# A change to a kernel

A Trainium2 kernel in Tile. Each change is traced through the code before it is run; then its result is given, and at the end why.

## The inputs

From the reference program:

~~~python
kernel_name = 'mk_decoder_postln_d1_seqx_r8_9e42a9'
~~~

The reference program's inputs, by name, type and shape:

~~~text
x: float32 [8, 128, 512]
ctx_4096: float32 [8, 128, 512]
L0_attn_scales_q: float32 [4, 4096]
L0_attn_scales_k: float32 [4, 1024]
L0_attn_scales_v: float32 [4, 1024]
L0_attn_scales_o: float32 [32, 512]
L0_attn_qw_q: int32 [512, 4096]
L0_attn_qw_k: int32 [512, 1024]
L0_attn_qw_v: int32 [512, 1024]
L0_attn_qw_o: int32 [4096, 512]
L0_xattn_Wq: float32 [512, 512]
L0_xattn_bq: float32 [512]
L0_xattn_Wk: float32 [512, 512]
L0_xattn_bk: float32 [512]
L0_xattn_Wv: float32 [512, 512]
L0_xattn_bv: float32 [512]
L0_ffn_weight: float32 [512, 512]
L0_ffn_lora_A: float32 [8, 512, 16]
L0_ffn_lora_B: float32 [8, 16, 512]
L0_ffn_gw1: float32 [32, 512]
L0_ffn_gb1: float32 [32]
L0_ffn_ln_gamma: float32 [32]
L0_ffn_ln_beta: float32 [32]
L0_ffn_gw2: float32 [8, 32]
L0_ffn_gb2: float32 [8]
~~~

## The kernel

This version passes the check below. Parts that the changes do not touch are left out, as marked.

~~~python
import math
from contextlib import ExitStack
import concourse.bass as bass
import concourse.tile as tile
from concourse import mybir
from concourse.bass import ts
from concourse.masks import make_causal_mask, make_identity
from concourse._compat import with_exitstack
F32 = mybir.dt.float32
F32R = mybir.dt.float32r
BF16 = mybir.dt.bfloat16
I32 = mybir.dt.int32
# ... lines 13 to 16 left out
P = 128
B, S, D = 8, 128, 512
N = B * S
KT = D // P
NH, NKV, HD = 32, 8, 128
REP = NH // NKV
COLS = (REP + 2) * HD
ZERO = 8.0
XH, XD = 16, 32
NE, R, TOPK = 8, 16, 2
GH = 4 * NE
FW = D + NE * R + GH
CAPACITY = int(3.0 * N / NE)
ALPHA = 1.0 / R
EPS = 1e-5
NEG = -1e30
HALF = 4
HN = HALF * S
LOAD = 10
# ... lines 36 to 41 stand in the diff
W_AT = (16, 17, 18, 23)
X_AT = (14, 15, 16, 17)
RAMP = 11
# ... lines 45 to 51 stand in the diff
SUM_ORDER = (0, 1, 2)
DIRECT = (6,)
FACTORS_AT = (1, 2)
WEIGH0_ON = 'vvgg'
WEIGH1_ON = 'vvgg'
LADD_AT = 4
GSUM_ON = 'g'
AV_SEQ = 'LAHXfNEJBWWhhGffKkfkMPWW'
GATES = ((0, 4, 'av'), (4, 2, 'sc'), (6, 1, 'po'), (7, 1, 'tr'))
# ... lines 61 to 63 left out
EVACUATE_ON = 'a'
LAST = (4, 5, 3, 0, 1, 2, 6, 7)
AGAIN = ((0, 'po'), (1, 'av'), (2, 'tr'))
END_SEQ = 'XefNPgfoTEfhGfOTfchusCfwppUUsFFfwpFDrFDfUrFDrFDFDFDDD'
SOFT_ON = 'v'
LOW_TURNS = ((0, 4, 'tr'), (4, 4, 'av'))
SPREADS = ((4, 2, 'v'), (0, 4, 'v'), (6, 2, 'g'))
WEIGHT_TURNS = ((0, 2, 'po'), (2, 4, 'av'), (6, 2, 'tr'))
# ... lines 72 to 78 stand in the diff
D_EXP = 3
D_NORM = 6
# ... lines 81 to 93 stand in the diff
S_EXP = 3
S_NORM = 7
# ... lines 96 to 105 stand in the diff
DELAYS = {
    "pl": (S_PL, D_PL),
    "cl": (S_CL, D_CL),
    "exp": (S_EXP, D_EXP),
    "norm": (S_NORM, D_NORM),
# ... lines 111 to 133 stand in the diff
def decoder_kernel(ctx: ExitStack, tc: tile.TileContext, a: dict, out: bass.AP):
    nc = tc.nc
    const = ctx.enter_context(tc.tile_pool(name="const", bufs=1))
    stat = ctx.enter_context(tc.tile_pool(name="stat", bufs=4))
    banks = ctx.enter_context(tc.tile_pool(name="banks", bufs=1, space=PSUM))
    def bank(tag, name, shape=(P, 512)):
        return banks.tile(
            list(shape), F32, tag=tag, name=name, bufs=BANKS[tag]
        )
    def pool(name, side="left", bufs=1):
        cm = tc.tile_pool(name=name, bufs=bufs, side=side)
        return cm, cm.__enter__()
    def close(cm):
# ... lines 147 to 162 stand in the diff
    def split(hi, lo, src, lo_engine=None):
        nc.scalar.copy(hi, src)
        (lo_engine or nc.vector).tensor_tensor(lo, src, f32(hi), ALU.subtract)
    def split2(hi, lo, src, n=1):
        nc.scalar.copy(hi, src)
        later(n, lambda: nc.vector.tensor_tensor(lo, src, f32(hi), ALU.subtract))
    def statistics(x, name, wait=0, aggregations=None, eps=None):
        st = stat.tile([P, 6], F32, tag="bn", name=f"bn_{name}")
# ... lines 171 to 173 left out
        def epsilon(engine):
            engine.tensor_scalar(rstd[:], mv[:, 1:2], EPS, None, ALU.add)
# ... lines 176 to 185 left out
        else:
            aggregations.append(aggregate)
        if aggregations is None:
            later(wait, power)
        else:
            aggregations.append(power)
        return mv, rstd
    def normalised(x, name):
# ... lines 194 to 198 left out
        nc.vector.tensor_scalar(rstd[:], mv[:, 1:2], EPS, None, ALU.add)
        nc.gpsimd.tensor_tensor(rstd[:], rstd[:], minus_half[:], ALU.pow)
        nmr = stat.tile([P, 1], F32, tag="nmr", name=f"nmr_{name}")
        nc.gpsimd.tensor_scalar(nmr[:], mv[:, 0:1], rstd[:], -1.0, ALU.mult, ALU.mult)
        return lambda: nc.scalar.activation(x, x, AF.Identity, scale=rstd[:], bias=nmr[:])
    def layernorm(dst, t, tag, wait=0):
        mv, rstd = statistics(acc[:, t, :], f"{tag}{t}", wait)
        return lambda: nc.vector.tensor_scalar(dst, acc[:, t, :], mv[:, 0:1], rstd[:], ALU.subtract, ALU.mult)
    delayed, slot, starting, instance = [], [0], [True], {}
    def later(n, f, projects=False):
        if slot[0] == 0 or n == 0:
            return f()
        delayed.append((slot[0] + n, f, projects))
    def delay(name):
        return DELAYS[name][0 if starting[0] else 1]
    def engine(name):
        n = instance[name] = instance.get(name, -1) + 1
        first = FIRST_ON[name]
        return nc.vector if (first[n] if n < len(first) else THEN_ON[name]) == "v" else nc.gpsimd
    def tick():
        slot[0] += 1
        due = sorted((d for d in delayed if d[0] <= slot[0]), key=lambda d: d[0])
        delayed[:] = [d for d in delayed if d[0] > slot[0]]
        for d in due:
            d[1]()
    def flush(of=(False, True)):
# ... lines 225 to 228 left out
    att_cm, att = pool("att")
    proj_cm, proj = pool("proj", "right")
    xp_cm, xp = pool("xp", "right")
    xh = xp.tile([P, KT, N], F32R, name="xh")
    xl = xp.tile([P, KT, N], F32R, name="xl")
    def load_qkv(g, w, kt):
        raw = proj.tile([P, COLS], I32, tag="raw", name=f"raw{g}_{kt}", bufs=3)
        nc.sync.dma_start(raw[:], a["qkv"][g, kt])
# ... lines 237 to 252 stand in the diff
        def whole(kt):
            if kt == 0:
                parts.append(bank("proj", f"ps{n}"))
            for i, (y, x) in enumerate(((w[:, kt, ts(j, HD)], xh), (w0_low(j)[:, kt, :], xh), (w[:, kt, ts(j, HD)], xl))):
                nc.tensor.matmul(
                    parts[0][:], y, x[:, kt, ts(hf, HN)], start=(kt == 0 and i == 0), stop=(kt == KT - 1 and i == 2)
                )
            if kt == KT - 1:
                nc.scalar.copy(dst, parts[0][:])
# ... lines 262 to 265 left out
        def group(kt):
            ps = bank("proj", f"ps{n}_{kt}")
            for i, x in enumerate((xh, xl)):
                nc.tensor.matmul(
                    ps[:], w[:, kt, ts(j, HD)], x[:, kt, ts(hf, HN)], start=(i == 0), stop=(i == 1)
                )
            sc = scales[:, g, j, kt : kt + 1]
            if kt == 0:
                p = proj.tile([P, HN], F32, tag="part", name=f"part{n}", bufs=4)
                nc.scalar.activation(p[:], ps[:], AF.Copy, scale=sc)
                parts.append(p)
            else:
                to = dst if kt == KT - 1 else parts[0][:]
                nc.vector.scalar_tensor_tensor(to, ps[:], sc, parts[0][:], ALU.mult, ALU.add)
# ... lines 280 to 282 left out
    def table(x):
        return x.unsqueeze(1).to_broadcast([P, HALF, S])
    def seqs(x):
        return x.rearrange("p (b s) -> p b s", b=HALF)
    def roped(g, hf, w, j, dst, m):
        n = f"{g}_{hf}_{j}"
        h = HD // 2
        x = proj.tile([P, HN], F32, tag="x", name=f"x{n}", bufs=3)
        def rope():
            sw = proj.tile([P, HN], F32, tag="sw", name=f"sw{n}", bufs=3)
            nc.sync.dma_start(sw[0:h], x[h:P])
            nc.sync.dma_start(sw[h:P], x[0:h])
            t = proj.tile([P, HN], F32, tag="t", name=f"t{n}", bufs=2)
            later(delay("cos"), lambda: engine("cos").tensor_tensor(seqs(t[:]), seqs(x[:]), table(cos_t[m]), ALU.mult), True)
# ... lines 297 to 322 stand in the diff
        for r in range(REP):
            nc.tensor.matmul(sc[:, r, :], t["q"][:, r, ts(j, S)], t["k"][:, ts(j, S)], start=True, stop=True)
        nmx = stat.tile([P, REP], F32, tag="nmx", name=f"nmx{n}")
        p = att.tile([P, REP, S], F32, tag="p", name=f"p{n}", bufs=LEAD + 1)
        for r in range(REP):
            nc.vector.tensor_tensor_reduce(
                out=p[:, r, :], in0=sc[:, r, :], in1=causal[:], scale=-1.0, scalar=3e38,
                op0=ALU.add, op1=ALU.min, accum_out=nmx[:, r : r + 1],
            )
        den = stat.tile([P, REP], F32, tag="den", name=f"den{n}")
        rden = stat.tile([P, REP], F32, tag="rden", name=f"rden{n}")
        def exponentials():
            for r in range(REP):
                nc.scalar.activation(
                    p[:, r, :], p[:, r, :], AF.Exp, scale=-1.0, bias=nmx[:, r : r + 1],
                    accum_out=den[:, r : r + 1],
                )
        def normalise():
            nc.vector.reciprocal(rden[:], den[:])
            nc.gpsimd.tensor_tensor(p[:], p[:], rden[:].unsqueeze(2).to_broadcast([P, REP, S]), ALU.mult)
        later(delay("exp"), exponentials)
        later(delay("norm"), normalise)
        return p
    def attention_turn(g, b, p):
        n = f"{g}_{b}"
# ... lines 348 to 393 stand in the diff
    def load_x(hf, k):
# ... lines 395 to 401 stand in the diff
    PIECES = [(slice(2 * i, 2 * i + 2), REP - 1, 2) for i in range(2)]
# ... lines 403 to 409 stand in the diff
        c = slice(j * HD, (j + m) * HD)
        nc.sync.dma_start(wraw[:, kts, c], wview[0][:, kts, c])
    def piece(x, n):
        return x.rearrange("p (k c) -> p k c", c=PIECES[n][2] * HD)
    def spread(n, tag):
        ps = bank(tag, f"spread{n}")[:, : sizes[n]]
        nc.tensor.matmul(ps, one_row, spread_w0[:1, starts[n] : starts[n + 1]], start=True, stop=True)
        return piece(ps, n)
    def load_spread(n0, n1):
        c = slice(starts[n0], starts[n1])
        nc.sync.dma_start(spread_w0[:, c], a["scales_first"][0, c].partition_broadcast(P))
    def scale_w0(n, scs):
        kts, j, m = PIECES[n]
        c = slice(j * HD, (j + m) * HD)
        x = piece(proj.tile([P, HN], F32, tag="part", name=f"scaled{n}", bufs=4)[:, : sizes[n]], n)
        nc.vector.scalar_tensor_tensor(x, wraw[:, kts, c], ZERO, scs, ALU.subtract, ALU.mult)
        nc.scalar.copy(w[:, kts, c], x)
        e = nc.vector if W0_ON[n] == "v" else nc.gpsimd
        if j + m <= REP:
            e.tensor_tensor(w0_q[:, kts, c], x, f32(w[:, kts, c]), ALU.subtract)
        else:
            for i in range(m):
                ci = slice(i * HD, (i + 1) * HD)
                e.tensor_tensor(w0_low(j + i)[:, kts, :], x[:, :, ci], f32(w[:, kts, ts(j + i, HD)]), ALU.subtract)
# ... lines 434 to 441 left out
    causal32 = proj.tile([P, P], F32, tag="x", name="causal32", bufs=3)
    make_causal_mask(nc, causal32, NEG)
    nc.vector.tensor_copy(causal[:], causal32[:])
    gw2 = const.tile([GH + 1, NE], F32, name="gw2")
    xb = {m: const.tile([P, KT], F32, name=f"xb{m}") for m in "kq"}
    rows = {"gb1": const.tile([P, GH], F32, name="row_gb1")}
    columns = {m: const.tile([GH, 1], F32, name=f"column_{m}") for m in ("gamma", "beta")}
    def load_small():
        nc.sync.dma_start(gw2[:], a["gw2T"])
        for m in "kq":
            nc.sync.dma_start(xb[m][:], a[f"b{m}T"])
        for m in columns:
            nc.sync.dma_start(columns[m][:], a[m])
# ... lines 455 to 477 stand in the diff
        bv_raw = att.tile([P, HN], F32, tag="k", name="bv_raw", bufs=2)[:2, :]
        nc.sync.dma_start(bv_raw, a["bv"].partition_broadcast(2))
        bias = kv.tile([2, D], F32R, name="bv_rows")
        both = kv.tile([2, P], F32R, name="both_rows")
        xk["cm"], work = pool("xwork", "right")
        c = xk["c"] = {
            m: [work.tile([P, HALF, KT, S], F32R, tag=f"c{m}{hf}", name=f"ctx{m}{hf}") for hf in range(2)] for m in "hl"
        }
        w = xk["w"]
        def bias_rows():
            nc.scalar.activation(both[:], ident[:2, :], AF.Copy, bias=1.0, scale=0.0)
            nc.scalar.copy(bias[:], bv_raw)
            nc.vector.tensor_tensor(bv_raw, bv_raw, f32(bias[:]), ALU.subtract)
            nc.vector.tensor_scalar(bias[:], f32(bias[:]), ident[:2, 0:1], None, ALU.mult)
            nc.vector.scalar_tensor_tensor(bias[:], bv_raw, ident[:2, 1:2], f32(bias[:]), ALU.mult, ALU.add)
        def context(hf, n):
            for kt in range(KT):
                x = (
                    c["h"][hf][:, :, kt, :],
                    c["l"][hf][:, :, kt, :],
                    seqs(xk[f"ctx{hf}"][:, kt, :]),
                    nc.gpsimd if kt % 2 else nc.vector,
                )
                later(n + 3 * kt, lambda x=x: split(*x))
        def keys(hf, o):
            half_c = {m: x[hf].rearrange("p b k s -> p k b s") for m, x in c.items()}
            def dst():
                if len(xk["kT"]) == hf:
                    xk["kT"].append(kv.tile([P, KT, HN], F32, tag=f"kT{hf}", name=f"xkT{hf}"))
                return xk["kT"][hf][:, o, :]
            return x_projection(dst, "k", w["k"], half_c, hf, o)
        def vals(t):
            bk = []
            hf, j = divmod(t, HALF)
            def part(kt):
                if kt == 0:
                    bk.append(bank("proj", f"pxv{t}"))
                for i, (x, y) in enumerate((("h", "h"), ("h", "l"), ("l", "h"))):
                    nc.tensor.matmul(
                        bk[0][:], c[x][hf][:, j, kt, :], w["v"][y][:, kt, :], start=(kt == 0 and i == 0), stop=False
                    )
                if kt == KT - 1:
                    nc.tensor.matmul(bk[0][:], both[:], bias[:], start=False, stop=True)
                    nc.scalar.copy(values_of(t), bk[0][:])
# ... lines 522 to 528 stand in the diff
                late.extend(keys(hf, o))
        for t in range(B):
            values_late.extend(vals(t))
        xk["work"], xk["kv"], xk["v"] = work, kv, []
# ... lines 533 to 539 stand in the diff
        bk = []
        def part(kt):
            if kt == 0:
                bk.append(bank("proj", f"px{m}{hf}_{o}"))
            ps = seqs(bk[0]) if m == "k" else bk[0]
            for i, (p, y) in enumerate((("h", "h"), ("h", "l"), ("l", "h"))):
                nc.tensor.matmul(
                    ps[:],
                    w[p][:, kt, ts(o, P)],
                    x[y][:, kt],
                    start=(kt == 0 and i == 0),
                    stop=(kt == KT - 1 and i == 2),
                )
            if kt == KT - 1:
                nc.scalar.activation(dst(), bk[0][:], AF.Identity, bias=xb[m][:, o : o + 1])
        return [lambda kt=kt: part(kt) for kt in range(KT)]
    qkv_w, o_w, halves = {0: w}, {0: wo}, {}
    def half(h):
        g, hf = divmod(h, 2)
        if g not in o_w:
            o_w[g] = new_o(g)
        return projections(g, hf, qkv_w[g], o_w[g])
    ctx.enter_context(tc.manual_schedule(engines=ORDERED))
    slot[0] = 1
    halves[0], units = half(0)
    probs = {}
    load_spread(last, last + 1)
    load_w0(last)
    load_x(1, 0)
    load_x(1, 1)
    scs = [spread(n, ("sc", "tr")[n]) for n in range(2)]
    scs += [piece(spread_w0[:, starts[n] : starts[n + 1]], n) for n in range(2, len(PIECES))]
    for n in range(2):
        scale_w0(n, scs[n])
    for kt in range(KT):
        split_x(0, kt)
    for i in range(2 * KT):
        units.pop(0)()
        tick()
        if i in W0_AT:
# ... lines 580 to 585 stand in the diff
    for i, u in enumerate(units, KT):
        tick()
# ... lines 588 to 594 stand in the diff
            b = PROBS_AT.index(i)
            probs[b] = attention_probs(0, b, halves[0])
        u()
        tick()
    units = more
    assert len(units) <= RAMP + WINDOW[3]
    turned, outs = {}, []
    steps = NKV * B
    def at(s):
        g, b = divmod(s, B)
        return g, b, halves[s // HALF]
    for s in range(steps):
        g, b, t = at(s)
        if s == STARTING:
            starting[0] = False
        w = (s + LEAD) % HALF
        if w == 0:
            h = (s + LEAD) // HALF + 1
            if h < 2 * NKV:
# ... lines 614 to 634 stand in the diff
        b0 = HALF - LEAD
        if b0 <= b < b0 + KT and g + 2 < NKV:
            if b == b0:
                qkv_w[g + 2] = new_qkv(g + 2)
            load_qkv(g + 2, qkv_w[g + 2], b - b0)
# ... lines 640 to 646 stand in the diff
            tick()
            if what == "p":
                done += 1
                n = len(now) * done // slots - len(now) * (done - 1) // slots
                start = len(now) * (done - 1) // slots
                for u in now[start : start + n]:
                    u()
            elif what == "T":
                turned[s] = attention_turn(g, b, probs.pop(s))
            elif what == "A":
# ... lines 657 to 668 stand in the diff
    e2_cm, e2 = pool("e2")
    xq_cm, xq = pool("xq")
    xr_cm, xr = pool("xr", "right")
    x1 = [
# ... lines 673 to 679 stand in the diff
        nc.sync.dma_start(raw[:], a["WqT"][ts(kt, P), :])
        return lambda: split(wq["h"][:, kt, :], wq["l"][:, kt, :], raw[:], nc.gpsimd)
    turn_n = [0]
    def other_bank(name, shape=(P, 512)):
        turn_n[0] += 1
        return bank(("sc", "tr", "av", "po")[turn_n[0] % 4], name, shape)
    def transposed(tr, t):
        for kt in range(KT):
            nc.tensor.transpose(tr[:, kt, :], acc[:, t, ts(kt, P)], ident[:])
        return tr
    wq_loads = []
    for t in range(B):
        n = VALUES_FIRST * (t + 1) // B - VALUES_FIRST * t // B
# ... lines 693 to 695 left out
        if wq_loads:
            wq_loads.pop(0)()
        if t < KT:
            wq_loads.append(load_wq(t))
        tr = transposed(other_bank(f"tr_x1{t}", (P, KT, S)), t)
        hf, c = t // HALF, ts(t % HALF, S)
        split(x1[hf]["h"][:, :, c], x1[hf]["l"][:, :, c], tr[:])
# ... lines 703 to 707 left out
    def scores_of(c):
        k = c // 4
        if k not in quads:
            memory = {4: (e2, "x1h"), 5: (e2, "x1l"), 6: (xk["work"], "cl0"), 7: (xk["work"], "cl1")}
            if k in memory:
                pl, tag = memory[k]
                quads[k] = pl.tile([P, 4, HALF, S], F32, tag=tag, name=f"E{k}")
            else:
                quads[k] = ep.tile([P, 4, HALF, S], F32, tag=f"E{k}", name=f"E{k}")
# ... lines 717 to 721 left out
    SIZES = (4,) * EARLY + LATE_GROUPS
    FIRST = [sum(SIZES[:i]) for i in range(GROUPS + 1)]
# ... lines 724 to 727 left out
    tops, lsum, sums, added, order, at_end = {}, [], {}, {}, list(SUM_ORDER), []
# ... lines 729 to 734 left out
    def add_up():
        while order and order[0] in sums:
            k = order[0]
            n, terms = sums[k]
# ... lines 739 to 777 left out
    def close_group(gi):
        c0, n = FIRST[gi], SIZES[gi]
        early, last = gi < EARLY, gi == GROUPS - 1
        direct = gi in DIRECT
        part = None if direct else ep.tile([P, HALF, S], F32, tag="part", name=f"part{gi}", bufs=1)
# ... lines 783 to 787 left out
        def add(i):
# ... lines 789 to 804 left out
        at = max(soft[1], soft[2])
# ... lines 806 to 841 left out
        for _ in range(POPS if chunk(hf, m, rg) >= 2 * XH - 4 else 1):
# ... lines 843 to 860 left out
    for hf in range(2):
# ... lines 862 to 879 left out
    fw = xk["work"].tile([P, KT, D], F32, tag="xwvh", name="fw")
    fg = fwp.tile([P, KT, FW - D], F32, name="fg")
    lb = fwp.tile([P, D], F32, name="lb")
    for kt in range(KT):
# ... lines 884 to 886 left out
    for kt in range(KT):
# ... lines 888 to 890 left out
    def open_ffn():
        nonlocal fp, tmp, h, hT, onehot, chosen, top, pr, rank, ones, orders, weights, earlier, minus_one
        cm, fp = pool("f")
        shared = xk["work"].tile([P, 2, B, S], F32, tag="ch1", name="tmp_hT")
# ... lines 895 to 909 left out
        weights = fp.tile([P, TOPK, B, NE], F32, name="weights")
# ... lines 911 to 918 left out
        of, other = (rank[:].unsqueeze(i).to_broadcast([P, NE, NE]) for i in (2, 1))
# ... lines 920 to 924 left out
    total = ep.tile([P, HALF, S], F32, tag="part", name="total", bufs=1)[:, : 1 + LATE, :]
# ... lines 926 to 931 left out
        hf, j = divmod(b, HALF)
# ... lines 933 to 939 left out
    def turn_x2(t):
        tr = transposed(bank("tr", f"tr_x2{t}", (P, KT, S)), t)
        x2f[t] = fp.tile([P, KT, S], F32, tag="x2f", name=f"x2f{t}", bufs=3)
        nc.scalar.copy(x2f[t][:], tr[:])
    def gate_in(t):
        ps = bank("av", f"pg{t}", (P, FW - D))
        for kt in range(KT):
# ... lines 947 to 952 left out
    def main_product(t, tag):
        def part(kt):
            if t not in outp:
                outp[t] = bank(tag, f"pf{t}")
            nc.tensor.matmul(
                outp[t][:], x2f[t][:, kt, :], fw[:, kt, :], start=(kt == 0), stop=False, skip_group_check=True
            )
        return [lambda kt=kt: part(kt) for kt in range(KT)]
    def gate_turn(t, n, tag):
        tr = bank(tag, f"trh{t}", (P, 4, S))
# ... lines 963 to 972 left out
    def gate_top(t, n, pg):
# ... lines 974 to 977 left out
        def choose(k):
            gates = second[:] if k else pg[:]
            oh, largest = onehot[:, k, t : t + n, :], top[:, k, t : t + n]
# ... lines 981 to 1001 left out
        def values():
            both = second[:]
            (nc.gpsimd if SOFT_ON == "g" else nc.vector).tensor_tensor(
                both, onehot[:, :, t, :], rank_tiles[0][:, 0].unsqueeze(1).to_broadcast([P, TOPK, NE]), ALU.mult
            )
            nc.vector.tensor_reduce(top[:, :, t], both, AX.X, ALU.add)
# ... lines 1008 to 1013 left out
    def gate_softmax(t, n):
        p0, p1 = (pr[:, k, t : t + n] for k in range(TOPK))
        engine = nc.gpsimd if t and SOFT_ON == "g" else nc.vector
# ... lines 1017 to 1038 left out
    def engine_of(m, on=WEIGH_ON):
# ... lines 1040 to 1047 left out
    x2f, apply, norm, fill, avs, pg = {}, {}, {}, [], {}, {}
    def cross_values(i):
        av = bank("sc", f"xav{i}", (P, KT, S))
        hf, j = divmod(i, HALF)
# ... lines 1052 to 1061 left out
        avs[i] = fwp.tile([P, KT, S], F32, tag="raw", name=f"avs{i}", bufs=KT)
        nc.scalar.copy(avs[i][:], av[:])
    def cross_residual(i):
        tr = bank("po", f"tr_av{i}", (P, KT, S))
        for m in range(KT):
            nc.tensor.transpose(tr[:, m, :], avs[i][:, m, :], ident[:])
        res = acc[:, i, :].rearrange("p (d h) -> p d h", h=XH)
        nc.vector.tensor_tensor(
            res, res, tr[:].rearrange("p m (g d) -> p d m g", g=4).rearrange("p d m g -> p d (m g)"), ALU.add
        )
        apply[i] = normalised(acc[:, i, :], f"x{i}")
    def evacuate(t):
        if EVACUATE_ON == "a":
            nc.scalar.copy(acc[:, t, :], outp.pop(t)[:])
        else:
            nc.vector.tensor_copy(acc[:, t, :], outp.pop(t)[:])
    def gate(k, what):
# ... lines 1079 to 1081 left out
        elif what == "H":
            pg[k] = gate_top(t, n, gate_out(t, n, tag))
        else:
            pg[k].pop(0)()
    def step(what, i, state):
        if what == "L" and i - 1 in apply:
            apply.pop(i - 1)()
        elif what == "W" and i + 2 < B:
            m = state["w"] = state.get("w", -1) + 1
            weigh(i + 2, m, engine_of(m))
        elif what == "A" and i < B:
            cross_values(i)
        elif what == "B" and i < B:
            cross_residual(i)
        elif what == "X" and i:
            turn_x2(i - 1)
        elif what == "P" and i:
            norm[i - 1] = gate_in(i - 1)
        elif what == "N" and norm:
            norm.pop(min(norm))()
        elif (what == "G" and i == GATE_IN) or (what in "Hh" and i == GATE_IN + 1):
            gate(0, what)
        elif what == "M" and i == B - 1:
            apply.pop(i)()
        elif what == "k" and i == B - 1:
            gate(1, "h")
        elif what in "JK" and i == B - 1:
            gate(1, "GH"["JK".index(what)])
        elif what == "E" and i in EVACUATE:
            evacuate(EVACUATE.index(i))
        elif what == "f" and fill:
            fill.pop(0)()
    for i in range(B):
        state = {}
        for what in AV_SEQ:
            step(what, i, state)
# ... lines 1118 to 1124 stand in the diff
    allowed = fp.tile([P, TOPK, NE], F32, name="allowed")
    counts = []
    def count():
        if not counts:
            gate(3, "h")
            counts.append(bank("tr", "pcount", (P, TOPK, NE)))
            nc.tensor.matmul(counts[0][:], ones[:], earlier[:], start=True, stop=False)
            for t in range(LATE_SOFT, B - 1):
                nc.tensor.matmul(counts[0][:], ones[:], onehot[:, :, t, :], start=False, stop=False)
            return
        pc, t = counts[0], B - 1
        nc.tensor.matmul(pc[:], ones[:], onehot[:, :, t, :], start=False, stop=True)
        nc.vector.tensor_scalar(allowed[:], pc[:], float(CAPACITY), ALPHA, ALU.is_le, ALU.mult)
    def weight(t, n):
        nc.vector.tensor_tensor(
            weights[:, :, t : t + n, :],
            chosen[:, :, t : t + n, :],
            allowed[:].unsqueeze(2).to_broadcast([P, TOPK, n, NE]),
            ALU.mult,
        )
    def spread_weight(t, n, on):
        x, y = (weights[:, k, t : t + n, :].unsqueeze(3).to_broadcast([P, n, NE, R]) for k in range(TOPK))
        (nc.gpsimd if on == "g" else nc.vector).tensor_tensor(spread_out[:, t : t + n], x, y, ALU.add)
    def turn_low(n, size, tag):
        tr = bank(tag, f"trt{n}", (P, size, S))
        for i in range(size):
            nc.tensor.transpose(tr[:, i, :], tmp[:, LAST[n + i], :], ident[:])
        nc.scalar.copy(lows[:, n : n + size, :], tr[:])
    def turn_weight(n, size, tag):
        tr = bank(tag, f"trw{n}", (P, size, S))
        for i in range(size):
            nc.tensor.transpose(tr[:, i, :], shared_low[:, 1, LAST[n + i], :], ident[:])
        nc.vector.tensor_tensor(allowed_low[:, n : n + size, :], lows[:, n : n + size, :], tr[:], ALU.mult)
    def again(t, tag):
        outp[t] = bank(tag, f"pa{t}")
        nc.tensor.matmul(outp[t][:], ident[:], acc[:, t, :], start=True, stop=False, skip_group_check=True)
    def finish(n):
        t = LAST[n]
        whole = t in outp
        ps = outp[t] if whole else bank("tr", f"pl{t}")
        nc.tensor.matmul(ps[:], allowed_low[:, n, :], lb[:], start=not whole, stop=True, skip_group_check=True)
        y = ps[:]
        if not whole:
            y = acc[:, t, :]
            nc.vector.tensor_tensor(y, y, ps[:], ALU.add)
        mine = []
        mv, rstd = statistics(y, f"f{t}", aggregations=mine, eps=nc.vector if n >= B - 2 else None)
        while aggregations:
            aggregations.pop(0)()
        if n % 3 == 0:
            o = fp.tile([P, D], F32, tag="x2f", name=f"o{t}", bufs=3)
        else:
            o = fwp.tile([P, D], F32, tag="raw", name=f"o{t}", bufs=KT)
# ... lines 1178 to 1196 left out
    ends, before, aggregations = list(range(B)), [], []
    for what in END_SEQ:
# ... lines 1199 to 1214 left out
        elif what in "go":
# ... lines 1216 to 1218 left out
        elif what in "eE":
# ... lines 1220 to 1222 left out
        elif what in "cC":
# ... lines 1224 to 1234 left out
        elif what == "U":
            weight_turns.pop(0)()
        elif what in "FQ":
            while LAST[ends[0]] == 7 and fill:
                fill.pop(0)()
            if more:
                assert LAST[ends[0]] not in [t for t, _ in AGAIN] or LAST[ends[0]] in outp
            before.append(finish(ends.pop(0)))
            while what == "F" and aggregations:
                aggregations.pop(0)()
        elif what == "D":
            while len(before) == 1 and aggregations:
                aggregations.pop(0)()
            before.pop(0)()
# ... lines 1249 to 1251 left out
    close(xk["cm"])
    close(xk["kvcm"])
    close(e2_cm)
def kernel(**inputs):
# ... lines 1256 to 1259 left out
    def flatT(x):
        return x.reshape(-1, x.shape[-1]).T
    inv_freq = (1.0 / np.float32(10000.0) ** (np.arange(0, HD, 2, dtype=np.float32) / np.float32(HD))).astype(
# ... lines 1263 to 1265 left out
    cos, sin = np.cos(freqs), np.sin(freqs)
    cos, sin = np.concatenate([cos, cos]), np.concatenate([-sin, sin])
    scale = np.float32(1.0 / math.sqrt(HD))
    def by_head(x, heads):
        x = x.reshape(-1, P, NKV, heads * HD)
        return x.transpose(2, 0, 1, 3)
    def scales_by_head(x, heads):
        return x.reshape(KT, NKV, heads, HD).transpose(3, 1, 2, 0)
    def first_scales():
        q, k, v = (i[f"L0_attn_scales_{m}"][:, : n * HD] for m, n in (("q", REP), ("k", 1), ("v", 1)))
        early = np.concatenate([q[:, (REP - 1) * HD :], k], axis=1)
        return np.concatenate([x.reshape(-1) for x in (early, q[:, : (REP - 1) * HD], v)])[None]
    laid_out = {
        "x": i["x"],
        "xT": flatT(i["x"]),
        "ctxT": flatT(i["ctx_4096"]),
        "tables": np.stack([cos, cos * scale, sin, sin * scale], axis=1),
        "qkv": np.concatenate(
            [by_head(i[f"L0_attn_qw_{m}"], n) for m, n in (("q", REP), ("k", 1), ("v", 1))], axis=3
        ),
        "scales_first": first_scales(),
        "scales_qkv": np.concatenate(
# ... lines 1288 to 1294 stand in the diff
        "bqT": i["L0_xattn_bq"].reshape(KT, P).T,
        "bkT": i["L0_xattn_bk"].reshape(KT, P).T,
        "bv": i["L0_xattn_bv"],
        "fw": np.concatenate(
            [
                i["L0_ffn_weight"].T,
                i["L0_ffn_lora_A"].transpose(1, 0, 2).reshape(D, NE * R),
                i["L0_ffn_gw1"].T,
# ... lines 1303 to 1305 left out
        "loraB": i["L0_ffn_lora_B"].reshape(NE * R, D),
# ... lines 1307 to 1317 left out
    out = nc.dram_tensor("out", (B, S, D), F32, kind="ExternalOutput").ap()
# ... lines 1319 to 1322 left out
~~~

## The check

Each version is built for the chip and then run in the instruction-level simulator with its race detector on. The run must end, and the outputs must be finite and agree with the reference within bounds. A version can fail by a data race, a semaphore race, a deadlock, NaN or inf, wrong values, a read of memory that it has not written, or a refusal by the build. The simulator fills memory that was never written with NaN and refuses most reads of bytes that still belong to an earlier tile. Tile gives a tile its slot at its first write; tiles of one tag take their slots in the order in which the code first writes them, while other ready work may be reordered; a deadlock over slots is found when the kernel is built. The race detector takes semaphore waits and drains, with what follows from them, as order. Queue order serves between TensorE's matmuls and transposes, except in the row-tile case below; on another engine it does not order a compute instruction's write after an earlier compute instruction's read, whatever the distance. It also counts as data races, when nothing orders them, two engines on one PSUM bank and 32-partition quadrant, reads included; two matmuls from different row tiles of one tiling mode into one bank and quadrant; and two Pool instructions in which different Q7 cores both read or both write the same 16 partitions, the cores being counted from each operand's start partition. A wait on an engine's compute instruction covers its earlier compute instructions. Most reads of SBUF or PSUM bytes last written under another tensor's name are refused, padding included.

## Change 1, to the kernel above

~~~diff
--- before.py
+++ after.py
@@ -36,6 +36,8 @@
 OTHERS = {mybir.EngineType.DVE, mybir.EngineType.Activation, mybir.EngineType.Pool}
 ORDERED = OTHERS | {mybir.EngineType.PE}
 LEAD = 2
+LATE_UNITS = 4
+ATT_END = 'OOKOOXKOOXKOOXKOOXKOOKOOKOOKKKKKXKXKXKXK'
 PROBS_AT = (24, 28)
 AHEAD = 12
 O_AT = (11, 13, 23, 25)
@@ -45,7 +47,7 @@
 XL_ON = 'gvgv'
 VALUES_FIRST = 12
 VALUES_AT = (3, 3, 3, 3, 3, 3, 2)
-SCORE_BANKS = ('sc', 'tr', 'av', 'po', 'proj', 'proj')
+SCORE_BANKS = ('sc', 'tr', 'av', 'po', 'out', 'proj')
 EARLY_AT = 8
 POPS = 2
 LATE_GROUPS = (4, 4)
@@ -72,7 +74,10 @@
 APPLY_ON = 'ppppppav'
 WEIGH_ON = 'vvgg'
 FIRST_WEIGHED = (2, 0, 3, 1)
-SEQUENCE = 'TppApOVpOpOp'
+SEQUENCE = 'TpOpApOVpOpOp'
+OUT_LANES = ('po', 'out')
+END_LANES = ('po', 'out', 'sc', 'av')
+TINY = 1e-25
 WINDOW = (8, 7, 6, 3)
 D_PL = 2
 D_CL = 3
@@ -81,13 +86,11 @@
 D_COS = 4
 D_SIN = 10
 D_Q = 10
-D_ACC = 0
+D_OUT = 1
 D_STAT = 3
 D_POW = 3
 D_APPLY = 8
 D_W = 6
-D_OH = 3
-D_OL = 6
 D_VT = 6
 S_PL = 3
 S_CL = 5
@@ -96,10 +99,8 @@
 S_COS = 3
 S_SIN = 10
 S_Q = 10
-S_ACC = 0
+S_OUT = 1
 S_W = 6
-S_OH = 3
-S_OL = 8
 S_VT = 6
 S_LOAD = 11
 STARTING = 1
@@ -111,23 +112,20 @@
     "cos": (S_COS, D_COS),
     "sin": (S_SIN, D_SIN),
     "q": (S_Q, D_Q),
-    "acc": (S_ACC, D_ACC),
+    "out": (S_OUT, D_OUT),
     "w": (S_W, D_W),
-    "oh": (S_OH, D_OH),
-    "ol": (S_OL, D_OL),
     "vt": (S_VT, D_VT),
     "load": (S_LOAD, LOAD),
 }
 FC = 'vvvvvvvvvv'
 FQ = 'vgggvggggv'
 FS = 'gvvvvvvvvv'
-FO = 'gggg'
 W0_ON = 'ggvgvgv'
 W0_AT = (1, 2, 3, 6, 7)
 XL0_ON = 'vvvg'
-FIRST_ON = {"cos": FC, "q": FQ, "sin": FS, "ol": FO}
-THEN_ON = {"cos": "v", "q": "g", "sin": "g", "ol": "g"}
-BANKS = {"proj": 4, "sc": 1, "tr": 1, "av": 1, "po": 1}
+FIRST_ON = {"cos": FC, "q": FQ, "sin": FS}
+THEN_ON = {"cos": "v", "q": "g", "sin": "g"}
+BANKS = {"proj": 3, "out": 1, "sc": 1, "tr": 1, "av": 1, "po": 1}
 def f32(ap):
     return ap.bitcast(F32)
 @with_exitstack
@@ -147,16 +145,18 @@
         cm.__exit__(None, None, None)
     ident = const.tile([P, P], F32, name="ident")
     make_identity(nc, ident)
-    acc = const.tile([P, B, D], F32, name="acc")
+    accT = const.tile([P, KT, N], F32, name="accT")
+    acc = None
     first = stat.tile([P, 1], F32, tag="first", name="first", bufs=1)
     causal = const.tile([P, P], BF16, name="causal")
     tables = const.tile([P, 4, S], F32, name="tables")
     cos_t = {m: tables[:, i, :] for i, m in enumerate("kq")}
     sin_t = {m: tables[:, 2 + i, :] for i, m in enumerate("kq")}
     scales = const.tile([P, NKV, REP + 2, KT], F32, name="scales")
+    ratios = const.tile([P, KT, NH], F32, name="ratios")
     minus_half = const.tile([P, 1], F32, name="minus_half")
     nc.gpsimd.memset(minus_half[:], -0.5)
-    row0 = acc[0:1].rearrange("p b d -> p (b d)")
+    row0 = accT[0:1].rearrange("p k n -> p (k n)")
     one_row = row0[:, KT * COLS : KT * COLS + P]
     nc.gpsimd.memset(one_row, 1.0)
     nc.scalar.activation(first[:], minus_half[:], AF.Exp)
@@ -237,16 +237,10 @@
         for i in range(2):
             c = ts(i, COLS // 2)
             later(delay("load") + delay("w") * i, lambda c=c: nc.scalar.activation(w[:, kt, c], raw[:, c], AF.Copy, bias=-ZERO), True)
-    def load_o(g, woh, wol, i):
+    def load_o(g, wo, i):
         raw = proj.tile([P, D], I32, tag="oraw", name=f"oraw{g}_{i}", bufs=2)
-        sc = proj.tile([P, D], F32, tag="osc", name=f"osc{g}_{i}", bufs=2)
         nc.sync.dma_start(raw[:], a["qw_o"][ts(g * REP + i, P), :])
-        nc.sync.dma_start(sc[:], a["scales_o"][g * REP + i, :].partition_broadcast(P))
-        w = proj.tile([P, D], F32, tag="ow", name=f"ow{g}_{i}", bufs=2)
-        hi, lo = woh[:, i, :], wol[:, i, :]
-        later(delay("load"), lambda: nc.vector.scalar_tensor_tensor(w[:], raw[:], ZERO, sc[:], ALU.subtract, ALU.mult), True)
-        later(delay("load") + delay("oh"), lambda: nc.scalar.copy(hi, w[:]), True)
-        later(delay("load") + delay("ol"), lambda: engine("ol").tensor_tensor(lo, w[:], f32(hi), ALU.subtract), True)
+        later(delay("load"), lambda: nc.scalar.activation(wo[:, i, :], raw[:], AF.Copy, bias=-ZERO), True)
     def projection(g, hf, w, j, dst, then=None):
         n = f"{g}_{hf}_{j}"
         parts = []
@@ -297,26 +291,25 @@
             later(delay("sin"), lambda: engine("sin").tensor_tensor(seqs(sw[:]), seqs(sw[:]), table(sin_t[m]), ALU.mult), True)
             later(delay("q"), lambda: engine("q").tensor_tensor(dst, t[:], sw[:], ALU.add), True)
         return projection(g, hf, w, j, x[:], rope)
-    def values(g, hf, w, vh, vl):
+    def values(g, hf, w, v):
         n = f"{g}_{hf}"
         x = proj.tile([P, HN], F32, tag="x", name=f"xv{n}", bufs=3)
         def turn():
             tr = bank("tr", f"trv{n}", (P, HALF, HD))
             for t in range(HALF):
                 nc.tensor.transpose(tr[:, t, :], x[:, ts(t, S)], ident[:])
-            split2(vh[:], vl[:], tr[:])
+            nc.scalar.copy(v[:], tr[:])
         return projection(g, hf, w, REP + 1, x[:], lambda: later(delay("vt"), turn, True))
-    def projections(g, hf, w, wo):
+    def projections(g, hf, w):
         n = f"{g}_{hf}"
         q = att.tile([P, REP, HN], F32, tag="q", name=f"q{n}", bufs=2)
         k = att.tile([P, HN], F32, tag="k", name=f"k{n}", bufs=2)
-        vh = att.tile([P, HALF, HD], F32R, tag="vh", name=f"vh{n}", bufs=2)
-        vl = att.tile([P, HALF, HD], F32R, tag="vl", name=f"vl{n}", bufs=2)
+        v = att.tile([P, HALF, HD], F32, tag="v", name=f"v{n}", bufs=2)
         units = roped(g, hf, w, REP, k[:], "k")
         for r in (REP - 1, *range(REP - 1)):
             units += roped(g, hf, w, r, q[:, r, :], "q")
-        units += values(g, hf, w, vh, vl)
-        return {"q": q, "k": k, "vh": vh, "vl": vl, "wo": wo}, units
+        units += values(g, hf, w, v)
+        return {"q": q, "k": k, "v": v}, units
     def attention_probs(g, b, t):
         j, n = b % HALF, f"{g}_{b}"
         sc = bank("sc", f"sc{n}", (P, REP, S))
@@ -348,46 +341,67 @@
         tr = bank("tr", f"tr{n}", (P, REP, S))
         for r in range(REP):
             nc.tensor.transpose(tr[:, r, :], p[:, r, :], ident[:])
-        ph = att.tile([P, REP, S], F32R, tag="ph", name=f"ph{n}", bufs=2)
-        pl = att.tile([P, REP, S], F32R, tag="pl", name=f"pl{n}", bufs=2)
-        split2(ph[:], pl[:], tr[:], delay("pl"))
-        return ph, pl
-    def attention_values(g, b, t, ph, pl):
+        pt = att.tile([P, REP, S], F32, tag="pt", name=f"pt{n}", bufs=2)
+        nc.scalar.copy(pt[:], tr[:])
+        return pt
+    def attention_values(g, b, t, pt):
         j, n = b % HALF, f"{g}_{b}"
         av = bank("av", f"av{n}", (P, REP, S))
-        terms = ((t["vh"], ph), (t["vl"], ph), (t["vh"], pl))
-        for i, (v, pt) in enumerate(terms):
-            nc.tensor.matmul(av[:], v[:, j, :], pt[:], start=(i == 0), stop=(i == 2))
-        ch = att.tile([P, REP, S], F32R, tag="ch", name=f"ch{n}", bufs=2)
-        cl = att.tile([P, REP, S], F32R, tag="cl", name=f"cl{n}", bufs=2)
-        split2(ch[:], cl[:], av[:], delay("cl"))
-        return ch, cl
-    def attention_out(g, b, t, ch, cl):
-        woh, wol = t["wo"]
-        po = []
-        def part(i, c, w):
-            if i == 0:
-                po.append(bank("po", f"po{g}_{b}"))
-            for r in range(REP):
+        nc.tensor.matmul(av[:], t["v"][:, j, :], pt[:], start=True, stop=True)
+        if j == 0:
+            for m in "hl":
+                t["c" + m] = att.tile([P, REP, HN], F32R, tag="c" + m, name=f"c{m}{n}", bufs=2)
+        split2(t["ch"][:, :, ts(j, S)], t["cl"][:, :, ts(j, S)], av[:], delay("cl"))
+    def scale_ratios():
+        sign, inverse = (proj.tile([P, KT, NH], F32, name=f"ratio{m}") for m in range(2))
+        nc.vector.tensor_scalar(sign[:], ratios[:], 0.0, 2.0, ALU.is_ge, ALU.mult)
+        nc.vector.tensor_scalar(sign[:], sign[:], -1.0, None, ALU.add)
+        nc.vector.tensor_tensor(ratios[:], ratios[:], sign[:], ALU.mult)
+        nc.vector.scalar_tensor_tensor(ratios[:], ratios[:], TINY, sign[:], ALU.max, ALU.mult)
+        nc.vector.reciprocal(inverse[:], ratios[:])
+        r, i = (x[:].rearrange("p k (g r) -> p k g r", r=REP) for x in (ratios, inverse))
+        for k in range(KT):
+            nc.vector.tensor_tensor(r[:, k, :, : REP - 1], r[:, k, :, : REP - 1], i[:, k, :, 1:], ALU.mult)
+    def attention_out(g, hf, t, lanes):
+        sums = {}
+        def part(c, r):
+            if r == 0:
+                sums[c] = bank(lanes[c % len(lanes)], f"po{g}_{hf}_{c}")
+            ps = sums[c]
+            for i, m in enumerate("hl"):
                 nc.tensor.matmul(
-                    po[0][:], c[:, r, :], w[:, r, :], start=(r == 0 and i == 0), stop=(r == REP - 1 and i == 2)
+                    ps[:], o_w[g][:, r, ts(c, P)], t["c" + m][:, r, :],
+                    start=(r == 0 and i == 0), stop=(i == 1), skip_group_check=True,
                 )
-            if i == 2:
-                later(delay("acc"), lambda: nc.vector.tensor_tensor(acc[:, b, :], acc[:, b, :], po[0][:], ALU.add))
-                if g == NKV - 1:
-                    n = delay("acc") + D_STAT
-                    def normalise():
-                        later(D_APPLY, layernorm(acc[:, b, :], b, "a", D_POW))
-                    later(n, normalise)
-        return [lambda i=i, c=c, w=w: part(i, c, w) for i, (c, w) in enumerate(((ch, woh), (ch, wol), (cl, woh)))]
+            sc = ratios[:, c, g * REP + r : g * REP + r + 1]
+            to = accT[:, c, ts(hf, HN)]
+            if r < REP - 1 and n > 2 and c % 2:
+                nc.vector.tensor_scalar(ps[:], ps[:], sc, None, ALU.mult)
+            elif r < REP - 1:
+                later(delay("out"), lambda: nc.scalar.activation(ps[:], ps[:], AF.Copy, scale=sc))
+            elif g == 0:
+                later(delay("out"), lambda: nc.scalar.activation(to, ps[:], AF.Copy, scale=sc))
+            else:
+                later(
+                    delay("out"),
+                    lambda: nc.vector.scalar_tensor_tensor(to, ps[:], sc, to, ALU.mult, ALU.add),
+                )
+        n = len(lanes)
+        return [lambda c=c, r=r: part(c, r) for c0 in range(0, KT, n) for r in range(REP) for c in range(c0, c0 + n)]
+    def turn_out(b, tag):
+        tr = bank(tag, f"tro{b}", (P, KT, P))
+        for c in range(KT):
+            nc.tensor.transpose(tr[:, c, :], accT[:, c, ts(b, S)], ident[:])
+        nc.vector.tensor_tensor(acc[:, b, :], acc[:, b, :], tr[:].rearrange("p k n -> p (k n)"), ALU.add)
+        later(D_STAT, lambda: later(D_APPLY, layernorm(acc[:, b, :], b, "a", D_POW)))
     def new_qkv(g):
         return proj.tile([P, KT, COLS], F32R, tag="w", name=f"w{g}", bufs=2)
     def new_o(g):
-        return tuple(att.tile([P, REP, D], F32R, tag=f"wo{m}", name=f"wo{m}{g}", bufs=2) for m in "hl")
+        return att.tile([P, REP, D], F32R, tag="wo", name=f"wo{g}", bufs=2)
     w, wo = new_qkv(0), new_o(0)
     wraw = proj.tile([P, KT, COLS], I32, tag="w", name="wraw", bufs=2)
     xraw = [
-        att.tile([P, KT, HN], F32, tag=tag, name=f"xraw{hf}", bufs=2) for hf, tag in enumerate(("q", "woh"))
+        att.tile([P, KT, HN], F32, tag=tag, name=f"xraw{hf}", bufs=2) for hf, tag in enumerate(("q", "wo"))
     ]
     xview = a["xT"].rearrange("(k p) n -> p k n", p=P)
     wview = a["qkv"].rearrange("g k p c -> g p k c")
@@ -395,7 +409,7 @@
         nc.sync.dma_start(xraw[hf][:, ts(k, 2), :], xview[:, ts(k, 2), ts(hf, HN)])
     def split_x(hf, kt):
         split(xh[:, kt, ts(hf, HN)], xl[:, kt, ts(hf, HN)], xraw[hf][:, kt, :], nc.gpsimd if (XL0_ON, XL_ON)[hf][kt] == "g" else None)
-    w0_q = att.tile([P, REP, D], F32R, tag="wol", name="w0_q", bufs=2)
+    w0_q = att.tile([P, REP, D], F32R, tag="ch", name="w0_q", bufs=2)
     w0_kv = proj.tile([P, KT, 2 * HD], F32R, name="w0_kv")
     def w0_low(j):
         return w0_q[:, :, ts(j, HD)] if j < REP else w0_kv[:, :, ts(j - REP, HD)]
@@ -403,7 +417,7 @@
     PIECES += [(slice(i, i + 1), 0, REP - 1) for i in range(KT)] + [(slice(0, KT), REP + 1, 1)]
     sizes = [(k.stop - k.start) * m * HD for k, _, m in PIECES]
     starts = [sum(sizes[:n]) for n in range(len(PIECES) + 1)]
-    spread_w0 = acc[:].rearrange("p b d -> p (b d)")
+    spread_w0 = accT[:].rearrange("p k n -> p (k n)")
     nc.sync.dma_start(spread_w0[:1, : starts[2]], a["scales_first"][:, : starts[2]])
     def load_w0(n):
         kts, j, m = PIECES[n]
@@ -455,23 +469,30 @@
         nc.sync.dma_start(rows["gb1"][:], a["gb1"].partition_broadcast(P))
     late, values_late = [], []
     xk = {"w": {}}
-    def stage(m, tag):
-        raw = xk["raw" + m] = att.tile([P, KT, D], F32, tag=tag, name=f"xwraw{m}", bufs=2)
+    def stage(m, pool, tag):
+        raw = xk["raw" + m] = pool.tile([P, KT, D], F32, tag=tag, name=f"xwraw{m}", bufs=2)
         nc.sync.dma_start(raw[:], a[f"W{m}T"].rearrange("(k p) n -> p k n", p=P))
-    def weights(m, work, n):
+    def weights(m, work, n, step, projects=False):
         w = xk["w"][m] = {p: work.tile([P, KT, D], F32R, tag=f"xw{m}{p}", name=f"xw{m}{p}") for p in "hl"}
         for kt in range(KT):
-            c = w["h"][:, kt, :], w["l"][:, kt, :], xk["raw" + m][:, kt, :], nc.gpsimd
-            later(n + 4 * kt, lambda c=c: split(*c))
+            later(
+                n + step * kt,
+                lambda kt=kt: split(w["h"][:, kt, :], w["l"][:, kt, :], xk["raw" + m][:, kt, :], nc.gpsimd),
+                projects,
+            )
     def open_keys():
         close(xp_cm)
         xk["wcm"], work = pool("xwk")
-        weights("k", work, 2)
+        weights("k", work, 1, 3, True)
         raw = xk["ctx0"] = att.tile([P, KT, HN], F32, tag="q", name="ctxraw0", bufs=2)
         nc.sync.dma_start(raw[:], a["ctxT"].rearrange("(k p) n -> p k n", p=P)[:, :, ts(0, HN)])
     def open_cross():
         close(proj_cm)
+        nonlocal acc
         xk["kvcm"], kv = pool("xkv", "right")
+        acc = kv.tile([P, B, D], F32, name="acc")
+        for b in range(B):
+            nc.sync.dma_start(acc[:, b, :], a["x"][b])
         xk["kT"] = [kv.tile([P, KT, HN], F32, tag=f"kT{hf}", name=f"xkT{hf}") for hf in range(1)]
         raw = xk["ctx1"] = kv.tile([P, KT, HN], F32, tag="kT1", name="ctxraw1")
         nc.sync.dma_start(raw[:], a["ctxT"].rearrange("(k p) n -> p k n", p=P)[:, :, ts(1, HN)])
@@ -522,7 +543,7 @@
             return [lambda kt=kt: part(kt) for kt in range(KT)]
         context(0, 1)
         context(1, 16)
-        weights("v", work, 26)
+        weights("v", work, 26, 4)
         later(44, bias_rows)
         for hf in range(2):
             for o in range(KT):
@@ -533,7 +554,7 @@
     def values_of(t):
         hf, j = divmod(t, HALF)
         if len(xk["v"]) == hf:
-            pl, tag = ((xk["kv"], "v"), (xk["work"], "ch0"))[hf]
+            pl, tag = ((e2, "v"), (xk["work"], "ch0"))[hf]
             xk["v"].append(pl.tile([P, HALF, D], F32, tag=tag, name=f"xv{hf}"))
         return xk["v"][hf][:, j, :]
     def x_projection(dst, m, w, x, hf, o):
@@ -556,9 +577,7 @@
     qkv_w, o_w, halves = {0: w}, {0: wo}, {}
     def half(h):
         g, hf = divmod(h, 2)
-        if g not in o_w:
-            o_w[g] = new_o(g)
-        return projections(g, hf, qkv_w[g], o_w[g])
+        return projections(g, hf, qkv_w[g])
     ctx.enter_context(tc.manual_schedule(engines=ORDERED))
     slot[0] = 1
     halves[0], units = half(0)
@@ -580,6 +599,7 @@
             n = W0_AT.index(i) + 2
             scale_w0(n, scs[n])
     nc.sync.dma_start(scales[:], a["scales_qkv"])
+    nc.sync.dma_start(ratios[:], a["scales_o"])
     qkv_w[1] = new_qkv(1)
     halves[1], more = half(1)
     units, more = units + more[:AHEAD], more[AHEAD:]
@@ -588,7 +608,7 @@
         if i in X_AT:
             split_x(1, X_AT.index(i))
         if i in O_AT:
-            load_o(0, *wo, O_AT.index(i))
+            load_o(0, wo, O_AT.index(i))
         if i in W_AT:
             load_qkv(1, qkv_w[1], W_AT.index(i))
         if i in PROBS_AT:
@@ -614,21 +634,21 @@
                 halves[h], units = half(h)
             else:
                 units = []
-        if s < B // 2:
-            for i in range(2 * s, 2 * s + 2):
-                nc.sync.dma_start(acc[:, i, :], a["x"][i])
+        if s == 1:
+            scale_ratios()
         if s == B:
             load_small()
         if s == steps - 7:
-            stage("k", "woh")
-            stage("v", "wol")
+            stage("k", proj, "w")
         if s == steps - 6:
             open_keys()
         if s == steps - 5:
             flush((True,))
             open_cross()
+        if s == steps - 4:
+            stage("v", att, "wo")
         if not units and s >= steps - 4:
-            now, late = late[:8], late[8:]
+            now, late = late[:LATE_UNITS], late[LATE_UNITS:]
         else:
             n = WINDOW[w] if s else RAMP
             now, units = units[:n], units[n:]
@@ -637,10 +657,10 @@
             if b == b0:
                 qkv_w[g + 2] = new_qkv(g + 2)
             load_qkv(g + 2, qkv_w[g + 2], b - b0)
-        if b in (1, 2, 5, 7) and g + 1 < NKV:
-            if g + 1 not in o_w:
+        if b >= HALF and g + 1 < NKV:
+            if b == HALF:
                 o_w[g + 1] = new_o(g + 1)
-            load_o(g + 1, *o_w[g + 1], (1, 2, 5, 7).index(b))
+            load_o(g + 1, o_w[g + 1], b - HALF)
         slots = SEQUENCE.count("p")
         done = 0
         for i, what in enumerate(SEQUENCE):
@@ -657,12 +677,24 @@
                 if s + LEAD < steps:
                     probs[s + LEAD] = attention_probs(*at(s + LEAD))
             elif what == "V":
-                ctx_s = attention_values(g, b, t, *turned.pop(s))
+                attention_values(g, b, t, turned.pop(s))
             elif outs:
                 outs.pop(0)()
-        outs = attention_out(g, b, t, *ctx_s)
-    for u in outs:
-        u()
+        if b % HALF == HALF - 1:
+            outs += attention_out(g, b // HALF, t, OUT_LANES if s + 1 < steps else END_LANES)
+    ends = [0]
+    def turn_next():
+        turn_out(ends[0], "tr")
+        ends[0] += 1
+    for what in ATT_END:
+        tick()
+        if what == "O":
+            outs.pop(0)()
+        elif what == "K":
+            late.pop(0)()
+        else:
+            turn_next()
+    assert not outs and not late
     flush()
     close(xk["wcm"])
     close(att_cm)
@@ -673,7 +705,7 @@
         {m: p.tile([P, KT, HN], F32R, tag=f"x1{m}", name=f"x1{m}{hf}") for m in "hl"}
         for hf, p in enumerate((e2, xq))
     ]
-    qT = xq.tile([P, KT, N], F32, name="xqT")
+    qT = accT
     wq = {m: xq.tile([P, KT, D], F32R, name=f"xwq{m}") for m in "hl"}
     def load_wq(kt):
         raw = xr.tile([P, D], F32, tag="raw", name=f"xwraw{kt}", bufs=2)
@@ -1118,7 +1150,7 @@
         while fill:
             fill.pop(0)()
         if i:
-            fill.extend(main_product(i - 1, "proj"))
+            fill.extend(main_product(i - 1, "out" if i == 4 else "proj"))
     shared_low = ep.tile([P, 2, B, S], F32, tag="E0", name="low")
     lows, spread_out = shared_low[:, 0], shared_low[:, 1].rearrange("p t (e r) -> p t e r", r=R)
     allowed_low = ep.tile([P, B, S], F32, tag="E1", name="allowed_low")
@@ -1288,7 +1320,7 @@
             [scales_by_head(i[f"L0_attn_scales_{m}"], n) for m, n in (("q", REP), ("k", 1), ("v", 1))], axis=2
         ),
         "qw_o": i["L0_attn_qw_o"],
-        "scales_o": i["L0_attn_scales_o"],
+        "scales_o": i["L0_attn_scales_o"].reshape(NH, KT, P).transpose(2, 1, 0),
         "WqT": i["L0_xattn_Wq"].T,
         "WkT": i["L0_xattn_Wk"].T,
         "WvT": i["L0_xattn_Wv"].T,
~~~

### Trace

**Step 1. The diff in order.**
- Constants: LATE_UNITS 4 and ATT_END are new. The fifth SCORE_BANKS entry becomes 'out'. SEQUENCE gains an O (13 characters), and OUT_LANES, END_LANES and TINY are new. D_OUT replaces the acc, oh and ol delays.
- BANKS: proj goes 4 to 3, out 1 is new, still eight.
- const: acc becomes accT [P, KT, N]; ratios is new; row0 and one_row move onto accT.
- load_o: one F32R tile of the raw integer minus 8; osc and ow are gone.
- values, attention_turn, attention_values: F32 v and pt; ch and cl become per-half [P, REP, HN].
- scale_ratios, attention_out (transposed, scaled in PSUM) and turn_out are new.
- Tags: wo is one tag of two slots; xraw1 uses wo; w0_q uses ch.
- stage, weights, open_keys, open_cross: raw k in proj "w", raw v in att "wo" at steps-4; acc is now in xkv, loaded from x.
- xv half 0 moves to e2, qT is accT, main_product at i == 4 uses "out", scales_o is re-laid.

**Step 2. Is the scaling algebra right?** `r[:, k, :, : REP - 1] * i[:, k, :, 1:]` makes entry r equal to s_r/s_{r+1} for r = 0..2 and leaves s_3. The bank holds c0w0, then is multiplied by s0/s1, gains c1w1, and so on; the last product with s3 gives the sum of s_r c_r w_r. Zero scales become 1e-25 through `ALU.max, ALU.mult` with sign 1, so the reciprocal is finite. The index `g * REP + r` matches `.reshape(NH, KT, P).transpose(2, 1, 0)`: partition is the feature within chunk c, and output rows are features. The algebra holds.

**Step 3. Does PSUM accumulate onto an engine-scaled value?** `start=(r == 0 and i == 0)` sets the written bits over all 512 columns and 128 partitions. The Trainium skill's PSUM page says ScalarE and VectorE writes leave the bits alone and a later matmul without the first flag adds where the bit is set. Each lane has its own bank, so no other group clears them. Both engines write fp32, which is legal.

**Step 4. Does each scaling come before the next matmul of its lane?** In SEQUENCE the Os sit at 2, 6, 9 and 11. With two lanes the order is (0,0),(1,0),(0,1),(1,1); one lane recurs at 2→9, 6→11, 9→next 2. The delayed activation fires one tick later, so before it. In the tail, four lanes recur every fourth O, and odd chunks scale at once on vector. `n` is bound to len(lanes) before any part runs. The final read of a po tile is likewise emitted before the next po tile opens.

**Step 5. Do the counts close?** A half gives 4×4 = 16 parts, and four steps pop 4 each. The half pushed at s=59 empties at s=63. ATT_END has 16 O. Keys are 2×4×4 = 32; s=60..63 take 4 each and ATT_END has 16 K. X occurs eight times. `assert not outs and not late` holds.

**Step 6. Could slots of wo, ch or w form a cycle?** wo order: xraw1, wo0, wo1, ... wo(g+1) is first written from b=4 of g, while wo(g-1) was last read at b=3 of g. xwrawv comes at s=60; wo6's last matmul is at s=59. w0_q's slot goes to the second c tile, written at s=4; the g=0 projections end by s=1 (RAMP then WINDOW[3]). c of half h is read through half h+1, and its slot is rewritten in half h+2. The lo of j=3 lands at tick 10, before the next O. xwrawk takes w6's slot at s=57, after half 13 is projected. Every one is released by earlier instructions.

**Step 7. Is anything read before it is written?** Raw v is looked up inside the lambda, due 26 ticks after s=59, thus in s=61, after stage at s=60. Raw k is split 1 to 10 ticks into s=58, before `close(proj_cm)`. ratios is loaded before the loop and scaled at s=1; first use is s=4. accT is first written by g=0 with a plain activation, after the spread_w0 reads. acc is bound at s=59 through nonlocal and loaded whole; turn_out reads it only in ATT_END. values_of uses e2 only after it opens.

**Step 8. Are the turns early?** X at ticks 5, 9, 13, 17 read hf 0; its last accumulation is one tick after the O at index 11 of s=63. X at 32 onward read hf 1, whose last O is at 26. Statistics hold at most four tiles per tag: the first batch applies by tick 28 and the second begins at 35. qT then rewrites the same accT tensor, so those reads are tracked.

**Step 9. Space.** In the loop proj loses 8 KiB and gains 1, att is level (wo -16, v -4, pt -4, c +24), ratios adds 0.5: smaller. At s=60: att 83968, xwk 16384, xkv 35328, xwork 49152, const about 20800, stat about 930, together about 206560 bytes of about 212,800. Later pools grow by 16 KiB once xq has gone, with totals partly hidden.

**Step 10. Does losing a proj bank deadlock the FFN tail?** Products t=0,1,2 take proj and t=3 takes out. t=4,5,6 reuse the slots of 0,1,2, which AGAIN rebuilds in po, av and tr, implying those were evacuated. The tag of t=7 is in left-out lines. Were it proj, it would wait for t=4's finish, issued later on TensorE. With 3 to 6 held and 0 to 2 in po, av, tr, the remaining bank is sc. The printed lines show no cycle, but this stays open.

**Step 11. Operands.** wo and c are written as F32R by their producers; v and pt are F32 on both sides. turn_out has one PSUM input. ratio0 and ratio1 carry distinct names.

**Step 12. Weighing.** No certain fault was met. The riskiest new access is the in-place PSUM scaling between accumulating matmuls, closed by `start=(r == 0 and i == 0)` with one group per bank. The residual doubts are t=7's bank and late space. The forecast is a pass.

Verdict before the run: it passes the check (chance of passing: 77 in 100).

### Result

The version passed the check. It also gave the right result on a Trainium2 chip.

## Why change 1 passed

A near version deadlocked:

~~~text
DeadlockException: Deadlock detected!
Tile raw3_3_1530 (needed by I-1531, InstDMACopy from kernel.py::236) is waiting for a slot of tag 'raw' of pool 'proj' (bufs=3); all of that tag's slots are held by raw3_0_1256, raw3_1_1355, raw3_2_1441.
Tile oraw2_2_1532 (needed by I-1533, InstDMACopy from kernel.py::242) is waiting for a slot of tag 'oraw' of pool 'proj' (bufs=2); all of that tag's slots are held by oraw2_0_1186, oraw2_1_1258.
Tile wo2_1185 (needed by I-1232, InstActivation from kernel.py::243) is waiting for a slot of tag 'wo' of pool 'att' (bufs=2); all of that tag's slots are held by wo0_91, wo1_541.
[cut]
~~~

From that version to this one (the hunks that bear on the fault; 5 others are left out):

~~~diff
--- before.py
+++ after.py
@@ -660,8 +658,8 @@
                 qkv_w[g + 2] = new_qkv(g + 2)
             load_qkv(g + 2, qkv_w[g + 2], b - b0)
-        if b in (1, 2, 5, 7) and g + 1 < NKV:
-            if g + 1 not in o_w:
+        if b >= HALF and g + 1 < NKV:
+            if b == HALF:
                 o_w[g + 1] = new_o(g + 1)
-            load_o(g + 1, o_w[g + 1], (1, 2, 5, 7).index(b))
+            load_o(g + 1, o_w[g + 1], b - HALF)
         slots = SEQUENCE.count("p")
         done = 0
~~~

The place most likely to break is the two-slot tag `wo`, now read one output part at a time. The parts of half 1 of g=0 join `outs` at the end of s=7 and leave four per step, so wo0 is read until the O at index 11 of s=11. wo2 must take wo0's slot. `if b >= HALF and g + 1 < NKV:` first loads it at s=12, after the last of those matmuls is issued.

The near version loads on `if b in (1, 2, 5, 7) and g + 1 < NKV:`. oraw2_0 is requested at s=9, and its activation falls due 10 ticks later, at index 9 of that step. Only six of the sixteen parts of half 1 have been issued by then.

The message shows this wait: wo2_1185, needed by I-1232, while wo0_91 and wo1_541 hold both slots. I-1232 stands in the ordered Activation stream. Behind it are the scalings that `attention_out` puts on `nc.scalar`, which later matmuls need, so wo0 is likely never released. The blocked Activation likely also keeps oraw2_0_1186, oraw2_1_1258 and the three raw3 tiles held.

The rule is the message's own: a tile waits until a slot of its tag is released. The listing is cut, and the load hunk alone was not run.

The trace in hindsight. The forecast was right. Step 6 decided it: "wo(g+1) is first written from b=4 of g, while wo(g-1) was last read at b=3 of g" is the order that the near version breaks. Step 12 nevertheless named the in-place PSUM scaling as the riskiest access.

Step 7 is false where it puts the first split of raw v at "26 ticks after s=59, thus in s=61". With 13 ticks a step from the start of s=59, tick 26 is the last of s=60, still after `stage("v", att, "wo")`.

Steps 9 and 10 rested partly on left-out lines. The pass settles that the late pools fit and that the bank of t=7 causes no deadlock.

To carry over. When a change spreads the reads of a two-slot weight tile over later steps, recount the step of its last read against the first write of the tile two generations on, with the load delay included.
